# A change to a kernel

A Trainium2 kernel in raw Bass. Each change is traced through the code before it is run; then its result is given, and at the end why.

## The inputs

From the reference program:

~~~python
kernel_name = 'mk_adaln_d2_jaxref_r8_2eeb36'
~~~

The reference program's inputs, by name, type and shape:

~~~text
L0_attn_x: float32 [16, 512, 128]
L0_attn_Wq: float32 [128, 512]
L0_attn_Wk: float32 [128, 512]
L0_attn_Wv: float32 [128, 512]
L0_attn_Wout: float32 [512, 128]
L0_attn_bout: float32 [128]
L0_ffn_w_gate: float32 [128, 8]
L0_ffn_w_expert: float32 [128, 128]
L0_ffn_b_expert: float32 [128]
L0_c: float32 [16, 128]
L0_wmod: float32 [128, 768]
L1_attn_Wq: float32 [128, 128]
L1_attn_Wk: float32 [128, 128]
L1_attn_Wv: float32 [128, 128]
L1_attn_bias_table: float32 [255, 16]
L1_attn_ln_gamma: float32 [128]
L1_attn_ln_beta: float32 [128]
L1_ffn_w_router: float32 [128, 8]
L1_ffn_w_gating: float32 [128, 8]
L1_ffn_w_gate: float32 [8, 128, 512]
L1_ffn_w_up: float32 [8, 128, 512]
L1_ffn_w_down: float32 [8, 512, 128]
L1_c: float32 [16, 128]
L1_wmod: float32 [128, 768]
~~~

## The kernel

This version passes the check below. Parts that the changes do not touch are left out, as marked.

~~~python
import numpy as np
import concourse.bass as bass
from concourse import mybir
from concourse.alu_op_type import AluOpType as ALU
from contextlib import ExitStack
F32 = mybir.dt.float32
F32R = mybir.dt.float32r
I32 = mybir.dt.int32
ACT = mybir.ActivationFunctionType
X = mybir.AxisListType.X
B, S, D = 16, 512, 128
P = 128
NC = S // P
EPS = 1e-5
H0, DH0 = 8, 64
PAIRS = H0 // 2
E0, CAP = 8, 100
SCALE0 = DH0 ** -0.5
H1 = 16
DH1 = D // H1
G, HG = 4, 4
QR = HG * DH1
SCALE1 = D ** -0.5
TAB = 255
E1, FF = 8, 512
FC = FF // P
TEMP = 0.1
# ... lines 28 to 44 stand in the diff
            steps.append(("mt0", p + 1))
        steps.append(("pv0", p, NC - 1))
    return steps + [("z0", PAIRS - 1)]
def attention1_steps():
    steps = [("proj1", 0)] + [("max1", 0, k) for k in (0, 1)] + [("v1",)]
    steps += [("max1", 0, k) for k in (2, 3, 4)] + [("proj1", 1)]
    steps += [("max1", 0, k) for k in (5, 6, 7)] + [("tv",), ("mt1", 0)]
    for g in range(G):
        for jc in range(NC):
            steps.append(("sc1", g, jc, 0))
            if jc:
                steps.append(("pv1", g, jc - 1))
            if g + 1 < G:
                steps.append(("max1", g + 1, 2 * jc))
            steps.append(("sc1", g, jc, 1))
            if g + 1 < G:
                steps.append(("max1", g + 1, 2 * jc + 1))
            if jc == 1 and 0 < g < G - 1:
                steps.append(("nat", g - 1))
        if g + 2 < G:
            steps.append(("proj1", g + 2))
        if g + 1 < G:
            steps.append(("mt1", g + 1))
        steps.append(("pv1", g, NC - 1))
        if g == G - 1:
            steps.append(("nat", g - 1))
        steps.append(("d1", g))
    return steps + [("nat", G - 1)]
def mixture_steps():
    steps = []
    for n in range(NF + 2):
        if n < NF:
            steps.append(("gu", n))
        if n >= 2:
            steps.append(("down", n - 2))
    return steps
# ... lines 81 to 98 stand in the diff
        steps.append(s)
        steps += AFTER.get(s, [])
        for _ in range(CHUNKS.get(s, 0)):
# ... lines 102 to 108 stand in the diff
UNITS = {"gates": 1, "ht": 1, "v0": 1, "proj0": 1, "max0": 1, "mt0": 1, "sc0": 1, "z0": 1, "out0": 1,
         "gate0": 1, "pos": 1, "v1": 1, "tv": 1, "proj1": 1, "max1": 1, "mt1": 1, "sc1": 1, "d1": 1,
         "nat": 1, "route": 1, "gu": 1}
class Phase:
    def __init__(self, steps, a, f):
        self.steps, self.a, self.f = steps, a, f
        using = [s for s in steps if s[0] in UNITS]
        first = -len(using) % NU
        self.slot, self.before, last = {}, {}, [None] * NU
        for n, s in enumerate(using):
            u = (first + n) % NU
            self.slot[s], self.before[s], last[u] = u, last[u], s
        self.last = last
    def of(self, *s):
        return self.f if s in F_SET else self.a
class Signal:
    def __init__(self, sem, per, base=0):
        self.sem, self.per, self.base = sem, per, base
    def wait(self, eng, batch, n=0):
        assert -self.per <= n < self.per
        if isinstance(batch, int) and batch * self.per + n + 1 <= 0:
            return
        eng.wait_ge(self.sem, batch * self.per + (n + 1 + self.base))
class Chain:
    def __init__(self, sem, per):
        self.sem, self.per, self.n = sem, per, 0
    def start(self):
        self.n = 0
    def link(self, ins):
        self.n += 1
        ins.then_inc(self.sem, 1)
    def wait(self, eng, batch):
        eng.wait_ge(self.sem, batch * self.per + self.n)
    def end(self):
        assert self.n == self.per, (self.sem, self.n)
def build_program(nc, x, cT, wmod, wqkv0, wout0, bout0, wg0, we0, be0, wqk1, wv1T, table, t_last,
                  gamma, beta, wr1, wgu1, wd1, out):
    ctx = ExitStack()
    with ctx:
# ... lines 148 to 154 left out
        wo = sb("wo", [P, PAIRS, D])
# ... lines 156 to 159 left out
        w1 = sb("w1", [P, 2, 2, G, 3, QR], F32R)
# ... lines 161 to 165 left out
        wgu = sb("wgu", [P, E1, 2, FF])
# ... lines 167 to 182 left out
        gates = sb("gates", [P, 4, D])
# ... lines 184 to 188 left out
        nrm = sb("nrm", [P, NC, D])
# ... lines 190 to 192 left out
        xres = sb("xres", [P, NC, D])
# ... lines 194 to 196 left out
        PS = sb("PS", [P, 2, S])
        oT = sb("oT", [P, PAIRS, S])
        att = sb("att", [P, NC, D])
# ... lines 200 to 204 left out
        sc4 = sb("sc4", [P, 8, NC])
        cs = sb("cs", [P, NC, E0])
        oh = sb("oh", [P, NC, E0])
        tv = sb("tv", [P, D])
        ks = sb("ks", [96, S], F32R)
        rz1 = sb("rz1", [P, NC, HG])
        g1 = sb("g1", [P, D])
        fT = sb("fT", [P, 2, S], F32R)
        xf = sb("xf", [P, NC, D])
        gbf = sb("gbf", [P, D])
        cw = sb("cw", [P, NC, E1])
        hs = sb("hs", [P, 4, S])
        acc = sb("acc", [P, NC, D])
        ws = sb("ws", [P, 2, 2, 2, FF // 2], F32R)
        V1 = V[:, :, :].rearrange("p c (h m) -> p c h m", h=H1)
        X1 = [qk[:, i, 0, 0, :] for i in range(2)]
        K1 = [qk[:, i, 2:4, :, :].rearrange("p a b n -> p (a b) n") for i in range(2)]
# ... lines 222 to 228 stand in the diff
        stage = Pt[:, :, :, :].rearrange("p a b n -> p (a b n)")
        raw0 = stage[:, 0:1536]
        rawm = stage[:, 1536:2560].rearrange("p (a b) -> p a b", a=8)
        raw1 = stage[:, 2560:2816].rearrange("p (a b) -> p a b", a=2)
        rawt = stage[0:H1, 2816:3200]
        craw = stage[:, 3200:3200 + 2 * B].rearrange("p (a b) -> p a b", a=2)
        cth = stage[:, 3232:3232 + 2 * B].rearrange("p (a b) -> p a b", a=2)
        t0 = stage[0:H1, 3264:3265]
        tabx = nc.dram_tensor("tabx", (H1, 384), F32).ap()
        ring = [ctx.enter_context(nc.psum_tensor(f"ring{u}", [P, 2, S], F32)) for u in range(NU)]
        O = ctx.enter_context(nc.psum_tensor("O", [P, S], F32))
        Y = ctx.enter_context(nc.psum_tensor("Y", [P, NC, D], F32))
        s_wq = sem("loaded_w0")
# ... lines 242 to 244 left out
        s_ffn = sem("loaded_ffn")
# ... lines 246 to 260 left out
        proj0_ps = signal("proj0_ps", PAIRS)
        max0_ps = signal("max0_ps", 4 * PAIRS)
        mt0_ps = signal("mt0_ps", PAIRS)
        sc0_ps = signal("sc0_ps", NC * PAIRS)
        pv0_ps = signal("pv0_ps", NC * PAIRS)
        z0_ps = signal("z0_ps", PAIRS)
# ... lines 267 to 271 left out
        proj1_ps = signal("proj1_ps", G)
        max1_ps = signal("max1_ps", 8 * G)
        mt1_ps = signal("mt1_ps", G)
        sc1_ps = signal("sc1_ps", 2 * NC * G)
        pv1_ps = signal("pv1_ps", NC * G)
        d1_ps = signal("d1_ps", G)
        nat_ps = signal("nat_ps", G)
        route_ps = signal("route_ps", 1)
        gu_ps = signal("gu_ps", NF)
        down_ps = signal("down_ps", NF)
# ... lines 282 to 286 left out
        hi0_up = signal("hi0_up", 4 * PAIRS)
        m0_up = signal("m0_up", PAIRS)
        p0_up = signal("p0_up", NC * PAIRS)
        oc0_up = signal("oc0_up", PAIRS)
# ... lines 291 to 293 left out
        hi1_up = signal("hi1_up", 2 * G)
        m1_up = signal("m1_up", G)
        p1_up = signal("p1_up", 2 * NC * G)
        ot1_up = signal("ot1_up", 2 * G)
        er_up = signal("er_up", 2)
        wshi_up = signal("wshi_up", 2 * E1)
        th_up = signal("th_up", NF)
        gates_up = signal("gates_up", 1)
# ... lines 302 to 307 left out
        lo0_up = signal("lo0_up", 4 * PAIRS)
        max0_up = signal("max0_up", 4 * PAIRS)
        rz0_up = signal("rz0_up", PAIRS)
        o0_up = signal("o0_up", PAIRS)
# ... lines 312 to 315 left out
        y0_up = signal("y0_up", 1)
        lo1_up = signal("lo1_up", 2 * G)
        max1_up = signal("max1_up", 8 * G)
        att_up = signal("att_up", G)
# ... lines 320 to 322 left out
        hs_up = signal("hs_up", NF)
# ... lines 324 to 326 left out
        dve_f = Chain(sem("vector_f"), NF + 20)
# ... lines 328 to 332 left out
        ps0_up = signal("ps0_up", 3 * PAIRS)
        ones1_up = signal("ones1_up", 1)
        vt_up = signal("vt_up", 1)
        km_up = signal("km_up", HG * G)
# ... lines 337 to 339 left out
        ws_up = signal("ws_up", 2 * E1)
        pool_a = Chain(sem("pool_a"), 2)
        hold_a = Chain(sem("pool_hold_a"), 8)
        hold_f = Chain(sem("pool_hold_f"), 1)
        x_in = signal("x_in", 16)
        dup0 = [[signal(f"dup0_{i}{h}", 32 * PAIRS // 2) for h in range(2)] for i in range(2)]
        stored = signal("stored", 16, 16)
        def freed_by(s):
            k = s[0]
            if k == "gates":
                return gates_up, 0
            if k == "ht":
                return {0: (hhi_up, 0), 1: (h32_up, 1), 2: (hhi_up, 1), 3: (hhif_up, 0)}[s[1]]
            if k == "v0":
                return v0_up, s[1]
            if k == "proj0":
                return lo0_up, 4 * s[1] + 3
            if k == "max0":
                return max0_up, 4 * s[1] + s[2]
            if k == "mt0":
                return m0_up, s[1]
            if k == "sc0":
                return p0_up, NC * s[1] + s[2]
            if k == "z0":
                return rz0_up, s[1]
            if k == "out0":
                return ga0_up, 0
            if k == "gate0":
                return y0_up, 0
            if k == "pos":
                return kept_up, 0
            if k == "v1":
                return v1_up, 0
            if k == "tv":
                return tv_up, 0
            if k == "proj1":
                return lo1_up, 2 * s[1] + 1
            if k == "max1":
                return max1_up, 8 * s[1] + s[2]
            if k == "mt1":
                return m1_up, s[1]
            if k == "sc1":
# ... lines 382 to 386 left out
            if k == "route":
# ... lines 388 to 390 left out
        last = Phase(F_STEPS, None, B - 1)
        def run(eng, parts, chains=()):
            def walk(phase):
                for c in chains:
                    c.start()
                for s in phase.steps:
                    if s[0] in parts:
                        parts[s[0]](phase, *s[1:])
            walk(first)
            with eng.Fori(1, B) as t:
                walk(Phase(LOOP_STEPS, t, t - 1))
            walk(last)
# ... lines 403 to 409 stand in the diff
        @block.sync
        def _(sp):
            xv = x.rearrange("b (c p) d -> b p c d", p=P)
            ov = out.rearrange("b (c p) d -> b p c d", p=P)
            sp.dma_start(xin[:, :, :], xv[0]).then_inc(x_in.sem, 16)
            sp.dma_start(craw, cT).then_inc(s_mod, 16)
            sp.dma_start(rawm.rearrange("p (l k) d -> p l k d", l=2)[:, :, 0:2, :],
                         wmod[:, :, 0:2, :]).then_inc(s_mod, 16)
            sp.dma_start(rawm.rearrange("p (l k) d -> p l k d", l=2)[:, :, 2:4, :],
                         wmod[:, :, 3:5, :]).then_inc(s_mod, 16)
            for k in range(2):
                sp.dma_start(wgate[:, :, k, :], wmod[:, :, 2 + 3 * k, :]).then_inc(s_mod, 16)
# ... lines 422 to 432 left out
            sp.dma_start(wgu[:, :, :, :], wgu1).then_inc(s_ffn, 16)
            sp.dma_start(wd[:, :, :, :], wd1).then_inc(s_ffn, 16)
# ... lines 435 to 446 left out
            def proj0(ph, p):
                t, i = ph.a, p % 2
                for h in range(2):
                    r, o = (slice(0, 64), slice(64, 128)) if h == 0 else (slice(64, 128), slice(0, 64))
                    hi0_up.wait(sp, t, 4 * p + h)
                    sp.dma_start(as32(qk[0:64, i, 2, h, :]), as32(qk[r, i, 0, h, :])
                                 ).then_inc(dup0[i][h].sem, 16)
                    hi0_up.wait(sp, t, 4 * p + 2 + h)
                    sp.dma_start(as32(qk[o, i, 1, h, :]), as32(qk[r, i, 1, h, :])
                                 ).then_inc(dup0[i][h].sem, 16)
            def down(ph, n):
                if n == NF - 1:
                    fout_up.wait(sp, ph.f, 0)
                    sp.dma_start(ov[ph.f], acc[:, :, :]).then_inc(stored.sem, 16)
            run(sp, {"load": load, "proj0": proj0, "down": down})
            sp.wait_ge(stored.sem, 16 * (B + 1))
        @block.gpsimd
        def _(pool):
# ... lines 465 to 470 left out
            pool.affine_select(out=upper[:, :], in_=upper[:, :], compare_op=ALU.is_ge, fill=0.0,
                               base=0, pattern=[[1, P]], channel_multiplier=-1).then_inc(s_gconst, 1)
            for qd in range(3):
                for lo in (True, False):
                    mk = mask[QR * qd:QR * qd + QR, :]
                    pool.affine_select(out=mk, in_=mk, compare_op=ALU.is_ge, fill=0.0,
# ... lines 477 to 484 left out
            def hold(chain, batch):
                if chain.n or (chain is hold_a and not isinstance(batch, int)):
                    chain.wait(pool, batch)
                k = int(chain is hold_f)
                chain.link(pool.tensor_tensor(idle[0:1, k:k + 1], neghalf[0:1, 0:1], neghalf[0:1, 0:1],
                                              ALU.mult))
            def keep(ph):
                fout_up.wait(pool, ph.f, -1)
                hold(hold_f, ph.f)
                pool.tensor_copy(gbf[:, :], gates[:, 3, :]).then_inc(gbf_up.sem, 1)
                pool.tensor_copy(modf[:, :], modb[:, 6:8]).then_inc(gbf_up.sem, 1)
            def mod(ph):
# ... lines 497 to 502 left out
                hold(hold_a, ph.a)
# ... lines 504 to 506 left out
            def sel(ph):
                for i in range(2):
                    sc1_ps.wait(pool, ph.a, -9 if i == 0 else -1)
                    hold(hold_a, ph.a)
                    pool.tensor_copy(qk[0:96, i, 3, :, :], ident[0:96, 64:66].unsqueeze(2)
                                     .broadcast_to([96, 2, S])).then_inc(sel_up.sem, 1)
            def xp(ph):
                t = ph.a
                gates_up.wait(pool, t, 0)
# ... lines 516 to 519 left out
                pool.tensor_tensor(gbo[:, :], gates[:, 0, :], bo[:, :], ALU.mult).then_inc(pool_a.sem, 1)
                pool_a.n += 1
                pool_a.wait(pool, t)
                pool.tensor_tensor(xres[:, :, :], xin[:, :, :], gbo[:, :].unsqueeze(1).broadcast_to([P, NC, D]),
                                   ALU.add).then_inc(xp_up.sem, 1)
            def ln(ph, n):
# ... lines 526 to 528 left out
            def pv0(ph, p, jc):
                t = ph.a
                if jc == 0:
                    return
                p0_up.wait(pool, t, NC * p + jc)
                if jc == 1:
                    if p:
                        z0_ps.wait(pool, t, p - 1)
                    pool.tensor_tensor(PS[:, :, :], Pt[:, 0, :, :], Pt[:, 1, :, :], ALU.add
                                       ).then_inc(ps0_up.sem, 1)
                else:
                    ps0_up.wait(pool, t, 3 * p + jc - 2)
                    pool.tensor_tensor(PS[:, :, :], PS[:, :, :], Pt[:, jc, :, :], ALU.add
                                       ).then_inc(ps0_up.sem, 1)
            def out0(ph):
                out0_ps.wait(pool, ph.a)
                hold(hold_a, ph.a)
                pool.memset(V1[:, :, :, DH1:], 1.0).then_inc(ones1_up.sem, 1)
            def v1(ph):
                t = ph.a
                v1_up.wait(pool, t)
                pool.tensor_tensor(vt.rearrange("p c (h m) -> p c h m", h=H1), V1[:, :, :, 0:DH1],
                                   t254[:, :, :].unsqueeze(1).broadcast_to([P, NC, H1, DH1]),
                                   ALU.mult).then_inc(vt_up.sem, 1)
            def tv_step(ph):
                t = ph.a
                pool.tensor_tensor(g1[:, :], gates[:, 2, :], gam[:, :], ALU.mult).then_inc(g1_up.sem, 1)
                pool.tensor_tensor(gbo[:, :], gates[:, 2, :], bet[:, :], ALU.mult).then_inc(pool_a.sem, 1)
                pool_a.n += 1
                pool_a.wait(pool, t)
                nrm_up.wait(pool, t, 2)
                pool.tensor_tensor(xres[:, :, :], xres[:, :, :],
                                   gbo[:, :].unsqueeze(1).broadcast_to([P, NC, D]), ALU.add
                                   ).then_inc(xb_up.sem, 1)
            def proj1(ph, g):
                t = ph.a
                lo1_up.wait(pool, t, 2 * g + 1)
                hold(hold_a, ph.a)
                for h in range(HG):
                    pool.tensor_scalar(K1[g % 2][0:96, h, :], as32(ks[:, :]), mask[:, h:h + 1], 1.0,
                                       ALU.mult, ALU.mult).then_inc(km_up.sem, 1)
# ... lines 570 to 581 stand in the diff
                pool.tensor_copy(K1[i][96:128, :, :],
                                 ident[96:128, 96:96 + HG].unsqueeze(2).broadcast_to([32, HG, S])
# ... lines 584 to 590 stand in the diff
            act.wait_ge(s_mod, 80)
            act.activation(cth, craw, TANH, scale=0.5).then_inc(s_th, 1)
            def ht(ph, l):
                t = ph.a
                u = unit(ph, "ht", l)
                if l == 3:
                    htf_ps.wait(act, ph.f)
                    gbf_up.wait(act, ph.f, 1)
                    s, c = modf[:, 0:1], modf[:, 1:2]
                    act.activation(fh, u[:, 0, :], ID, bias=s, scale=c).then_inc(h32f_up.sem, 1)
                    act.activation(fT[:, 0, :], u[:, 0, :], ID, bias=s, scale=c).then_inc(hhif_up.sem, 1)
                    return
                ht_ps.wait(act, t, l)
# ... lines 604 to 610 left out
            def v0(ph, i):
# ... lines 612 to 614 left out
                act.activation(V[:, 2 * i:2 * i + 2, :], unit(ph, "v0", i)[:, :, :], COPY).then_inc(v0_up.sem, 1)
            def proj0(ph, p):
                proj0_ps.wait(act, ph.a, p)
                u, i = unit(ph, "proj0", p), p % 2
# ... lines 619 to 621 left out
                        act.activation(qk[r, i, k, h, :], u[r, k, :], COPY).then_inc(hi0_up.sem, 1)
            def mt0(ph, p):
                mt0_ps.wait(act, ph.a, p)
                u = unit(ph, "mt0", p)
                act.activation(qk[64:66, p % 2, 2, :, :], u[0:2, 0, :].unsqueeze(1).broadcast_to([2, 2, S]),
                               COPY).then_inc(m0_up.sem, 1)
            def sc0(ph, p, jc):
                t = ph.a
                sc0_ps.wait(act, t, NC * p + jc)
                if p == 0:
                    pv1_ps.wait(act, t, -1)
                else:
                    pv0_ps.wait(act, t, NC * (p - 1) + jc)
                    ps0_up.wait(act, t, 3 * (p - 1) + max(jc - 1, 0))
                act.activation(Pt[:, jc, :, :], unit(ph, "sc0", p, jc)[:, :, :], EXP,
                               scale=SCALE0).then_inc(p0_up.sem, 1)
            def z0(ph, p):
                pv0_ps.wait(act, ph.a, NC * p + NC - 1)
                nat_ps.wait(act, ph.a, -1)
                act.activation(oT[:, p, :], O[:, :], COPY).then_inc(oc0_up.sem, 1)
            def gate0(ph):
                d0_up.wait(act, ph.a)
                act.activation(sm2[:, :, 0, :], sm[:, :, 0, :], EXP).then_inc(e0_up.sem, 1)
            def v1(ph):
                v1_ps.wait(act, ph.a)
                u = unit(ph, "v1")
                act.activation(V1[:, :, :, 0:DH1], u[:, 0, :].rearrange("p (c h m) -> p c h m", c=NC, h=H1),
                               COPY).then_inc(v1_up.sem, 1)
            def tv_step(ph):
                tv_ps.wait(act, ph.a)
                act.activation(tv[:, :], unit(ph, "tv")[:, 0, 0:D], COPY).then_inc(tv_up.sem, 1)
            def proj1(ph, g):
                t = ph.a
                proj1_ps.wait(act, t, g)
                u = unit(ph, "proj1", g)
# ... lines 657 to 660 left out
            def mt1(ph, g):
                mt1_ps.wait(act, ph.a, g)
                act.activation(X1[g % 2][96:100, :], unit(ph, "mt1", g)[0:4, 0, :], COPY).then_inc(m1_up.sem, 1)
            def sc1(ph, g, jc, hp):
                t, n = ph.of("sc1", g, jc, hp), 2 * (NC * g + jc) + hp
                sc1_ps.wait(act, t, n)
                if n >= 4:
                    pv1_ps.wait(act, t, (n - 4) // 2)
                act.activation(Pt[:, n % 4, :, :], unit(ph, "sc1", g, jc, hp)[:, :, :], EXP,
                               scale=SCALE1).then_inc(p1_up.sem, 1)
            def d1(ph, g):
                t = ph.of("d1", g)
                pv1_ps.wait(act, t, NC * g + NC - 1)
# ... lines 674 to 689 stand in the diff
                if n >= 4:
# ... lines 691 to 698 stand in the diff
                    gu_ps.wait(act, f, m - 3)
# ... lines 700 to 706 stand in the diff
            dve.memset(ones[:, :], 1.0).then_inc(s_const, 1)
            dve.memset(acc[:, :, :], 0.0).then_inc(fout_up.sem, 1)
            for i in range(2):
                dve.memset(as32(qk[:, i, :, :, :]), 0.0).then_inc(s_sel, 1)
            dve.wait_ge(s_th, 1)
            dve.scalar_tensor_tensor(cth, cth, 1.0, craw, ALU.add, ALU.mult).then_inc(s_silu, 1)
            dve.wait_ge(s_silu, 1)
            dve.tensor_scalar(sT[:, :, :], cth, 0.5, None, ALU.mult).then_inc(s_silu, 1)
            dve.wait_ge(s_wq, 16)
            dve.tensor_copy(w0[:, 0, :], raw0).then_inc(s_wsp, 1)
            dve.wait_ge(s_wsp, 1)
            dve.tensor_tensor(w0[:, 1, :], raw0, as32(w0[:, 0, :]), ALU.subtract).then_inc(s_wsp, 1)
            dve.wait_ge(s_w1, 16)
            for k in range(2):
                r = raw1[:, k, :].rearrange("p (g m) -> p g m", g=G).unsqueeze(2).broadcast_to([P, G, 3, QR])
                dve.tensor_copy(w1[:, 0, k, :, :, :], r).then_inc(s_wsp, 1)
                dve.wait_ge(s_wsp, 3 + 2 * k)
                dve.tensor_tensor(w1[:, 1, k, :, :, :], r, as32(w1[:, 0, k, :, :, :]), ALU.subtract
                                  ).then_inc(s_wsp, 1)
            dve.wait_ge(s_pm, 1)
            mp = ring[0][:, 0, 0:8 * B].rearrange("p (k b) -> p k b", k=8)
            dve.tensor_copy(modc[:, 0::2, :], mp[:, 0::2, :]).then_inc(s_modc, 1)
            dve.tensor_scalar(modc[:, 1::2, :], mp[:, 1::2, :], 1.0, None, ALU.add).then_inc(s_modc, 1)
            dve.wait_ge(s_tabx, 16)
            dve.tensor_copy(t0, rawt[:, P:P + 1]).then_inc(s_init, 1)
            dve.wait_ge(s_init, 1)
            dve.tensor_scalar(rawt[:, P:P + TAB], rawt[:, P:P + TAB], t0, None, ALU.subtract).then_inc(s_tab, 1)
            dve.wait_ge(s_small, 160)
            dve.tensor_copy(t254[:, :, :], tlast[:, :].unsqueeze(2).broadcast_to([P, H1, DH1])).then_inc(s_init, 1)
            A = dve_a
            def gates_step(ph):
                t = ph.a
                gates_ps.wait(dve, t)
# ... lines 740 to 750 stand in the diff
                    t, A, up = ph.a, dve_a, ve_up
                else:
                    t, A, up = ph.f, dve_f, vef_up
                if n == 0:
                    x_in.wait(dve, t, 15)
                src = (xin, xres, xres, att, xf)[n]
                for c in range(NC):
                    i = dve.bn_stats(st[:, c, :], src[:, c, :])
                A.link(i)
                A.wait(dve, t)
                dve.tensor_copy(ve[0:1, 0:1], st[0:1, 0, 0:1])
                for c in range(NC):
                    i = dve.bn_aggr(mv[:, c, :], st[:, c, :])
                A.link(i)
                A.wait(dve, t)
                dve.tensor_scalar(ve[:, :], mv[:, :, 1], EPS, None, ALU.add).then_inc(up.sem, 1)
            def lnb(ph, n):
                src, to = (xin, xres, xres, att, xf)[n], nrm if n < 3 else fn
                t, back, done = (ph.a, rstd_up, nrm_up) if n < 3 else (ph.f, rstdf_up, nrmf_up)
                back.wait(dve, t, n % 3)
                for c in range(NC):
                    i = dve.tensor_scalar(to[:, c, :], src[:, c, :], mv[:, c, 0:1], rstd[:, c:c + 1],
                                          ALU.subtract, ALU.mult)
                i.then_inc(done.sem, 1)
            def ht(ph, l):
# ... lines 776 to 778 left out
                if l == 3:
                    hhif_up.wait(dve, ph.f)
                    dve.tensor_tensor(fT[:, 1, :], fh, as32(fT[:, 0, :]), ALU.subtract).then_inc(hlof_up.sem, 1)
                    return
                hhi_up.wait(dve, t, l // 2)
                dve.tensor_tensor(hT[:, 1, :], h32[:, :], as32(hT[:, 0, :]), ALU.subtract
                                  ).then_inc(hlo_up.sem, 1)
            def proj0(ph, p):
                t, i = ph.a, p % 2
                u = unit(ph, "proj0", p)
                for h in range(2):
                    r, o = (slice(0, 64), slice(64, 128)) if h == 0 else (slice(64, 128), slice(0, 64))
                    hi0_up.wait(dve, t, 4 * p + h)
                    dve.tensor_tensor(qk[o, i, 0, h, :], u[r, 0, :], as32(qk[r, i, 0, h, :]), ALU.subtract
                                      ).then_inc(lo0_up.sem, 1)
                for h in range(2):
# ... lines 795 to 798 left out
                    dve.tensor_tensor(qk[0:64, i, 3, h, :], u[r, 1, :], as32(qk[r, i, 1, h, :]), ALU.subtract
                                      ).then_inc(lo0_up.sem, 1)
            def max0(ph, p, k):
                t = ph.a
                h, half = k // 2, k % 2
                max0_ps.wait(dve, t, 4 * p + k)
                dve.tensor_reduce(nm0[:, p % 2, 2 * half:2 * half + 2, h], unit(ph, "max0", p, k)[:, :, :], X,
                                  ALU.max, negate=True).then_inc(max0_up.sem, 1)
            def z0(ph, p):
                t = ph.a
                z0_ps.wait(dve, t, p)
                if p:
                    o0_up.wait(dve, t, p - 1)
                dve.reciprocal(rz0, unit(ph, "z0", p)[:, 0, :]).then_inc(rz0_up.sem, 1)
                rz0_up.wait(dve, t, p)
                oc0_up.wait(dve, t, p)
                dve.tensor_tensor(oT[:, p, :], oT[:, p, :], rz0, ALU.mult
                                  ).then_inc(o0_up.sem, 1)
            def wide(g):
                return g.unsqueeze(1).broadcast_to([P, NC, D])
# ... lines 819 to 824 stand in the diff
                xp_up.wait(dve, t)
                A.link(dve.tensor_tensor(xres[:, :, :], xres[:, :, :], nrm[:, :, :], ALU.add))
                A.wait(dve, t)
            def w8(ap):
                return ap.unsqueeze(2).broadcast_to([P, NC, E0])
            def gate0(ph):
                t = ph.a
                gate0_ps.wait(dve, t)
                lg = unit(ph, "gate0")[:, 0, 0:NC * E0].rearrange("p (c e) -> p c e", c=NC)
                A.link(dve.tensor_reduce(sc4[:, 0, :], lg, X, ALU.max))
                A.wait(dve, t)
                dve.tensor_tensor(sm[:, :, 0, :], lg, w8(sc4[:, 0, :]), ALU.subtract).then_inc(d0_up.sem, 1)
                d0_up.wait(dve, t)
                A.link(dve.scalar_tensor_tensor(sm3[:, :, :], sm[:, :, 0, :], 0.0,
                                                rev[:, :].unsqueeze(1).broadcast_to([P, NC, E0]),
                                                ALU.is_equal, ALU.mult))
                A.wait(dve, t)
                A.link(dve.tensor_reduce(sc4[:, 1, :], sm3[:, :, :], X, ALU.max))
                A.wait(dve, t)
                A.link(dve.tensor_tensor(oh[:, :, :], sm3[:, :, :], w8(sc4[:, 1, :]), ALU.is_equal))
                A.wait(dve, t)
                for c in range(1, NC):
                    i = dve.tensor_tensor(cs[:, c, :], cs[:, c - 1, :], oh[:, c - 1, :], ALU.add)
                    if c < NC - 1:
# ... lines 849 to 854 stand in the diff
                A.link(dve.reciprocal(sc4[:, 3, :], sc4[:, 2, :]))
            def pos(ph):
                t = ph.a
                pos_ps.wait(dve, t)
                ps = unit(ph, "pos")[:, 0, 0:NC * E0].rearrange("p (c e) -> p c e", c=NC)
                dve.scalar_tensor_tensor(sm3[:, :, :], ps, float(CAP), oh[:, :, :], ALU.is_le, ALU.mult
                                         ).then_inc(kept_up.sem, 1)
                A.link(dve.tensor_tensor(cs[:, 0, :], cs[:, NC - 1, :], oh[:, NC - 1, :], ALU.add))
                kept_up.wait(dve, t)
                A.link(dve.tensor_reduce(sc4[:, 4, :], sm3[:, :, :], X, ALU.add))
# ... lines 865 to 877 stand in the diff
                u = unit(ph, "proj1", g)
                hi1_up.wait(dve, t, 2 * g)
                dve.tensor_tensor(X1[g % 2][32:64, :], u[32:64, 0, :], as32(X1[g % 2][32:64, :]), ALU.subtract
                                  ).then_inc(lo1_up.sem, 1)
                hi1_up.wait(dve, t, 2 * g + 1)
                dve.tensor_tensor(ks[64:96, :], u[64:96, 1, :], as32(ks[64:96, :]), ALU.subtract
                                  ).then_inc(lo1_up.sem, 1)
            def max1(ph, g, k):
                t = ph.a
                h, half = k // 2, k % 2
                max1_ps.wait(dve, t, 8 * g + k)
                dve.tensor_reduce(nm1[:, g % 2, 2 * half:2 * half + 2, h], unit(ph, "max1", g, k)[:, :, :], X,
                                  ALU.max, negate=True).then_inc(max1_up.sem, 1)
            def nat(ph, g):
# ... lines 892 to 894 left out
                u = unit(ph, "nat", g)
                o = u[:, 0, :].rearrange("p (c q m) -> p c q m", c=NC, q=HG)
                d = u[:, 1, 0:2 * P].rearrange("p (c q m) -> p c q m", c=2, q=HG)
                a = att[:, :, QR * g:QR * g + QR].rearrange("p c (q m) -> p c q m", q=HG)
                C.link(dve.reciprocal(rz1[:, :, :], o[:, :, :, DH1]))
                C.wait(dve, t)
                C.link(dve.tensor_tensor(a, o[:, :, :, 0:DH1],
                                         rz1[:, :, :].unsqueeze(3).broadcast_to([P, NC, HG, DH1]), ALU.mult))
                C.wait(dve, t)
                dve.tensor_tensor(a[:, 0:2], a[:, 0:2], d[:, :, :, 0:DH1], ALU.add).then_inc(att_up.sem, 1)
                if g == G - 3:
                    C.end()
            def post1(ph):
                f = ph.f
                tv_up.wait(dve, f)
                att_up.wait(dve, f, G - 1)
                dve_f.link(dve.tensor_tensor(att[:, :, :], att[:, :, :], wide(tv[:, :]), ALU.add))
                dve_f.wait(dve, f)
                ln(ph, 3)
            def norm1(ph):
                f, A = ph.f, dve_f
                stored.wait(dve, f, -1)
                lnb(ph, 3)
                nrmf_up.wait(dve, f, 0)
                g1_up.wait(dve, f)
                A.link(dve.tensor_tensor(fn[:, :, :], fn[:, :, :], wide(g1[:, :]), ALU.mult))
                A.wait(dve, f)
                xb_up.wait(dve, f)
                dve.tensor_tensor(xf[:, :, :], fn[:, :, :], xres[:, :, :], ALU.add).then_inc(xf_up.sem, 1)
                xf_up.wait(dve, f)
            def route(ph):
                t, A = ph.f, dve_f
                route_ps.wait(dve, t)
                lg = unit(ph, "route")[:, 0, 0:NC * 2 * E1].rearrange("p (c k e) -> p (c k) e", c=NC, k=2)
                d = sm[:, :, :, :].rearrange("p c k e -> p (c k) e")
                A.link(dve.tensor_reduce(sc4[:, 0:2, :].rearrange("p a c -> p (a c)"), lg, X, ALU.max))
                A.wait(dve, t)
                dve.tensor_tensor(d, lg, sc4[:, 0:2, :].rearrange("p a c -> p (a c)").unsqueeze(2)
                                  .broadcast_to([P, 2 * NC, E1]), ALU.subtract).then_inc(rt_up.sem, 1)
                er_up.wait(dve, t, 1)
                s2 = sc4[:, 2:4, :].rearrange("p a c -> p (a c)")
                A.link(dve.tensor_reduce(s2, sm2[:, :, :, :].rearrange("p c k e -> p (c k) e"), X, ALU.add))
                A.link(dve.tensor_tensor(sm3[:, :, :], sm2[:, :, 0, :], sm2[:, :, 1, :], ALU.mult))
                A.wait(dve, t)
                A.link(dve.reciprocal(s2, s2))
                A.wait(dve, t)
                s2v = s2.rearrange("p (c k) -> p c k", k=2)
                A.link(dve.tensor_tensor(sc4[:, 4, :], s2v[:, :, 0], s2v[:, :, 1], ALU.mult))
                A.wait(dve, t)
                A.link(dve.tensor_tensor(sm3[:, :, :], sm3[:, :, :], w8(sc4[:, 4, :]), ALU.mult))
                A.wait(dve, t)
                A.link(dve.tensor_reduce(sc4[:, 5, :], sm3[:, :, :], X, ALU.add))
                A.wait(dve, t)
                A.link(dve.tensor_scalar(sc4[:, 5, :], sc4[:, 5, :], 1e-9, None, ALU.add))
                A.wait(dve, t)
                A.link(dve.reciprocal(sc4[:, 6, :], sc4[:, 5, :]))
                A.wait(dve, t)
                dve.tensor_tensor(cw[:, :, :], sm3[:, :, :], w8(sc4[:, 6, :]), ALU.mult).then_inc(cw_up.sem, 1)
            def gu(ph, n):
                f = ph.f
                u = unit(ph, "gu", n)
                s = hs[:, n % 4, :]
                th_up.wait(dve, f, n)
                dve_f.link(dve.scalar_tensor_tensor(s, s, 1.0, u[:, 0, :], ALU.add, ALU.mult))
                dve_f.wait(dve, f)
                dve.scalar_tensor_tensor(s, s, 0.5, u[:, 1, :], ALU.mult, ALU.mult).then_inc(hs_up.sem, 1)
            def down(ph, n):
# ... lines 962 to 970 left out
                for c in range(NC):
                    if e == 0:
                        i = dve.tensor_scalar(acc[:, c, :], Y[:, c, :], cw[:, c, e:e + 1], None, ALU.mult)
                    else:
                        i = dve.scalar_tensor_tensor(acc[:, c, :], Y[:, c, :], cw[:, c, e:e + 1], acc[:, c, :],
                                                     ALU.mult, ALU.add)
                i.then_inc(acc_up.sem, 1)
                if e == E1 - 1:
                    acc_up.wait(dve, f, e)
                    dve_f.link(dve.tensor_tensor(acc[:, :, :], acc[:, :, :], wide(gbf[:, :]), ALU.mult))
                    dve_f.wait(dve, f)
                    dve.tensor_tensor(acc[:, :, :], acc[:, :, :], xf[:, :, :], ALU.add).then_inc(fout_up.sem, 1)
                    dve_f.end()
            run(dve, {"gates": gates_step, "ln": ln, "lnb": lnb, "norm1": norm1, "ht": ht, "proj0": proj0, "max0": max0, "z0": z0,
                      "out0": out0, "gate0": gate0, "pos": pos, "proj1": proj1, "max1": max1, "nat": nat,
                      "post1": post1, "route": route, "gu": gu, "down": down}, [dve_a, dve_f])
        @block.tensor
        def _(pe):
# ... lines 989 to 1017 left out
            def gates_step(ph):
                t = ph.a
                u = claim(ph, "gates")
# ... lines 1021 to 1025 left out
            def ht(ph, l):
                u = claim(ph, "ht", l)
# ... lines 1028 to 1031 left out
                src, up = (nrm, ht_ps) if l < 3 else (fn, htf_ps)
# ... lines 1033 to 1035 left out
            def v0(ph, i2):
                t = ph.a
                u = claim(ph, "v0", i2)
# ... lines 1039 to 1044 left out
            def proj0(ph, p):
                t = ph.a
                u = claim(ph, "proj0", p)
# ... lines 1048 to 1052 left out
            def max0(ph, p, k):
                t, b = ph.a, p % 2
                u = claim(ph, "max0", p, k)
                h, half = k // 2, k % 2
                lo0_up.wait(pe, t, 4 * p + h)
                dup0[b][h].wait(pe, t, 32 * (p // 2) + 31)
                for j in range(2):
                    c = 2 * half + j
                    i = mm(u[:, j, :], qk[:, b, 0, h, c * P:(c + 1) * P], qk[:, b, 1, h, :])
                i.then_inc(max0_ps.sem, 1)
            def mt0(ph, p):
                u = claim(ph, "mt0", p)
# ... lines 1065 to 1068 left out
            def sc0(ph, p, jc):
                t, b = ph.a, p % 2
                u = claim(ph, "sc0", p, jc)
# ... lines 1072 to 1080 left out
            def pv0(ph, p, jc):
                t = ph.a
                p0_up.wait(pe, t, NC * p + jc)
                if p == 0:
                    v0_up.wait(pe, t, jc // 2)
                    if jc == 0:
                        ot1_up.wait(pe, t, -2)
                if jc == 0 and p:
                    oc0_up.wait(pe, t, p - 1)
                for h in range(2):
                    i = mm(O[64 * h:64 * h + 64, :], V[:, jc, 128 * p + 64 * h:128 * p + 64 * h + 64],
                           Pt[:, jc, h, :], start=jc == 0, stop=jc == NC - 1)
                i.then_inc(pv0_ps.sem, 1)
            def z0(ph, p):
                t = ph.a
                u = claim(ph, "z0", p)
                ps0_up.wait(pe, t, 3 * p + 2)
                for h in range(2):
                    i = mm(u[64 * h:64 * h + 64, 0, :], ones[:, 0:64], PS[:, h, :])
                i.then_inc(z0_ps.sem, 1)
            def out0(ph):
                t = ph.a
                u = claim(ph, "out0")
                o0_up.wait(pe, t, PAIRS - 1)
                for c in range(NC):
                    for p in range(PAIRS):
                        i = mm(u[:, 0, c * P:(c + 1) * P], oT[:, p, c * P:(c + 1) * P], wo[:, p, :],
                               start=p == 0, stop=p == PAIRS - 1)
                i.then_inc(out0_ps.sem, 1)
            def gate0(ph):
                t = ph.a
                u = claim(ph, "gate0")
# ... lines 1113 to 1119 left out
            def pos(ph):
                t = ph.a
                u = claim(ph, "pos")
# ... lines 1123 to 1126 left out
            def v1(ph):
                u = claim(ph, "v1")
# ... lines 1129 to 1132 left out
            def tv_step(ph):
                u = claim(ph, "tv")
# ... lines 1135 to 1138 left out
            def proj1(ph, g):
                t = ph.a
                u = claim(ph, "proj1", g)
# ... lines 1142 to 1147 left out
            def max1(ph, g, k):
                t, b = ph.a, g % 2
                u = claim(ph, "max1", g, k)
                h, half = k // 2, k % 2
                lo1_up.wait(pe, t, 2 * g)
                km_up.wait(pe, t, HG * g + h)
                for j in range(2):
                    c = 2 * half + j
                    i = mm(u[:, j, :], X1[b][0:96, c * P:(c + 1) * P], K1[b][0:96, h, :])
                i.then_inc(max1_ps.sem, 1)
            def mt1(ph, g):
                u = claim(ph, "mt1", g)
# ... lines 1160 to 1163 left out
            def sc1(ph, g, jc, hp):
                t, b = ph.of("sc1", g, jc, hp), g % 2
                u = claim(ph, "sc1", g, jc, hp)
# ... lines 1167 to 1201 left out
            def route(ph):
                u = claim(ph, "route")
# ... lines 1204 to 1208 left out
            def gu(ph, n):
                f = ph.f
                u = claim(ph, "gu", n)
# ... lines 1212 to 1214 left out
                ws_up.wait(pe, f, n // 2)
                for k in range(2):
                    i = split3(u[:, k, :], ws[:, i2, 0, k, c0:c0 + P], ws[:, i2, 1, k, c0:c0 + P],
# ... lines 1218 to 1228 left out
            run(pe, {"gates": gates_step, "ht": ht, "v0": v0, "proj0": proj0, "max0": max0, "mt0": mt0,
                     "sc0": sc0, "pv0": pv0, "z0": z0, "out0": out0, "gate0": gate0, "pos": pos, "v1": v1,
                     "tv": tv_step, "proj1": proj1, "max1": max1, "mt1": mt1, "sc1": sc1, "pv1": pv1,
                     "d1": d1, "nat": nat, "route": route, "gu": gu, "down": down})
# ... lines 1233 to 1268 left out
~~~

## The check

Each version is built for the chip and then run in the instruction-level simulator with its race detector on. The run must end, and the outputs must be finite and agree with the reference within bounds. A version can fail by a data race, a semaphore race, a deadlock, NaN or inf, wrong values, a read of memory that it has not written, or a refusal by the build. The simulator fills memory that was never written with NaN and refuses most reads of bytes that still belong to an earlier tile.

## Change 1, to the kernel above

~~~diff
--- before.py
+++ after.py
@@ -28,17 +28,19 @@
 NU = 3
 NF = E1 * FC
 def attention0_steps():
-    steps = [("proj0", 0), ("v0", 0), ("v0", 1)] + [("max0", 0, k) for k in range(4)]
-    steps += [("mt0", 0), ("proj0", 1), ("gates",)]
+    steps = [("proj0", 0), ("v0", 0), ("max0", 0, 0), ("max0", 0, 1), ("v0", 1), ("max0", 0, 2),
+             ("max0", 0, 3), ("proj0", 1), ("mt0", 0)]
     for p in range(PAIRS):
         for jc in range(NC):
             steps.append(("sc0", p, jc))
             if p + 1 < PAIRS:
                 steps.append(("max0", p + 1, jc))
-            if jc == 0 and p:
-                steps.append(("z0", p - 1))
             if jc:
                 steps.append(("pv0", p, jc - 1))
+            if jc == 1 and p:
+                steps.append(("z0", p - 1))
+            if jc == 2 and p == PAIRS - 1:
+                steps += [("gates",), ("xp",)]
         if p + 2 < PAIRS:
             steps.append(("proj0", p + 2))
         if p + 1 < PAIRS:
@@ -81,18 +83,19 @@
 ATTENTION1 = attention1_steps()
 CUT = ATTENTION1.index(("sc1", G - 1, 0, 1)) + 1
 A_STEPS = ([("load",), ("mod",), ("ln", 0), ("lnb", 0), ("ht", 0), ("sel",)] + attention0_steps()
-           + [("xp",), ("out0",), ("ln", 1), ("lnb", 1), ("ht", 1), ("gate0",), ("pos",),
+           + [("out0",), ("ln", 1), ("lnb", 1), ("ht", 1), ("gate0",), ("pos",),
               ("ln", 2), ("lnb", 2), ("ht", 2)]
            + ATTENTION1[:CUT])
 NORMS = [("post1",), ("norm1",), ("ln", 4), ("lnb", 4), ("ht", 3), ("route",)]
 F_STEPS = [("keep",)] + ATTENTION1[CUT:] + NORMS + mixture_steps()
 AFTER = {("load",): [("keep",)], ("lnb", 0): ATTENTION1[CUT:-4], ("ht", 0): ATTENTION1[-4:],
-         ("max0", 1, 2): [("post1",)], ("pv0", 1, 0): [("norm1",)], ("pv0", 1, 2): [("ln", 4)],
-         ("pv0", 1, 3): [("lnb", 4)], ("z0", 1): [("ht", 3)], ("pv0", 2, 0): [("route",)]}
+         ("pv0", 0, 2): [("post1",)], ("pv0", 1, 0): [("norm1",)], ("pv0", 1, 2): [("ln", 4)],
+         ("pv0", 1, 3): [("lnb", 4)], ("sc0", 2, 1): [("ht", 3)], ("z0", 1): [("route",)]}
 CHUNKS = {("pv0", 2, 1): 1, ("mt0", 3): 1, ("pv0", 3, 0): 1, ("pv0", 3, 1): 1, ("pv0", 3, 2): 1, ("pv0", 3, 3): 2,
           ("z0", 3): 2, ("out0",): 1, ("ln", 1): 1, ("lnb", 1): 1, ("ht", 1): 1, ("gate0",): 1, ("pos",): 1,
-          ("ln", 2): 1, ("lnb", 2): 1, ("ht", 2): 1, ("proj1", 0): 1, ("mt1", 0): 1}
-CHUNKS.update({("sc1", g, jc, 1): 1 for g in range(G - 1) for jc in range(NC)})
+          ("ln", 2): 1, ("lnb", 2): 1, ("ht", 2): 1, ("proj1", 0): 1, ("max1", 0, 4): 1, ("mt1", 0): 1}
+CHUNKS.update({("max1", g, k): 1 for g in range(1, G) for k in (1, 3, 5, 7)})
+del CHUNKS[("max1", G - 1, 7)]
 def loop_steps():
     steps, rest = [], mixture_steps()
     for s in A_STEPS:
@@ -102,7 +105,10 @@
             steps.append(rest.pop(0))
             if rest[0][0] == "down":
                 steps.append(rest.pop(0))
-    return steps + rest
+        if s == ("max1", G - 1, 7):
+            steps += rest
+    assert not [s for s in rest if s[0] == "gu"]
+    return steps
 LOOP_STEPS = loop_steps()
 F_SET = set(F_STEPS)
 assert len(LOOP_STEPS) == len(A_STEPS) + len(F_STEPS)
@@ -222,7 +228,7 @@
         OT = [oT[:, 0:2, :].rearrange("p a n -> p (a n)")[:, 0:S + 2 * P],
               oT[:, 2:4, :].rearrange("p a n -> p (a n)")[:, 0:S + 2 * P]]
         rz0 = nrm[:, :, :].rearrange("p c d -> p (c d)")
-        half = PS[:, 1, :].rearrange("p (k d) -> p k d", k=4)
+        half = att
         vt = PS[:, 0, :].rearrange("p (c d) -> p c d", c=NC)
         fn = acc
         fh = hs[:, 0, :]
@@ -403,7 +409,7 @@
         def unit(ph, *s):
             return ring[ph.slot[s]]
         def pieces(n):
-            return [m for m in ((0, 2) if n == 0 else (n + 2,)) if m % 2 == 0 and m < NF]
+            return [n + 2] if n and n % 2 == 0 and n + 2 < NF else []
         def as32(ap):
             return ap.bitcast(F32)
         block = ctx.enter_context(nc.Block())
@@ -570,12 +576,16 @@
             def post1(ph):
                 ln(ph, 3)
             def gu(ph, n):
-                f = ph.f
                 for m in pieces(n):
-                    e, q, i = m // 4, (m // 2) % 2, (m // 2) % 2
-                    wshi_up.wait(pool, f, m // 2)
-                    pool.tensor_tensor(ws[:, i, 1, :, :], wgu[:, e, :, q * 256:(q + 1) * 256],
-                                       as32(ws[:, i, 0, :, :]), ALU.subtract).then_inc(ws_up.sem, 1)
+                    lo_parts(ph.f, m)
+            def lo_parts(f, m):
+                e, q, i = m // 4, (m // 2) % 2, (m // 2) % 2
+                wshi_up.wait(pool, f, m // 2)
+                pool.tensor_tensor(ws[:, i, 1, :, :], wgu[:, e, :, q * 256:(q + 1) * 256],
+                                   as32(ws[:, i, 0, :, :]), ALU.subtract).then_inc(ws_up.sem, 1)
+            def norm1(ph):
+                for m in (0, 2):
+                    lo_parts(ph.f, m)
             pool.wait_ge(s_gconst, 21)
             for i in range(2):
                 pool.wait_ge(s_sel, i + 1)
@@ -584,7 +594,8 @@
                                  ).then_inc(s_gconst, 1)
             pool.wait_ge(s_gconst, 23)
             run(pool, {"keep": keep, "mod": mod, "sel": sel, "xp": xp, "ln": ln, "pv0": pv0, "out0": out0, "v1": v1,
-                       "tv": tv_step, "proj1": proj1, "post1": post1, "gu": gu}, [pool_a, hold_a, hold_f])
+                       "tv": tv_step, "proj1": proj1, "post1": post1, "norm1": norm1, "gu": gu},
+                [pool_a, hold_a, hold_f])
         @block.scalar
         def _(act):
             ID, EXP, TANH, COPY = ACT.Identity, ACT.Exp, ACT.Tanh, ACT.Copy
@@ -674,16 +685,16 @@
                 act.activation(OT[g % 2][:, 0:S], O[:, :], COPY).then_inc(ot1_up.sem, 1)
                 d1_ps.wait(act, t, g)
                 act.activation(OT[g % 2][:, S:S + 2 * P], unit(ph, "d1", g)[:, 0, 2 * P - 1::-1], COPY).then_inc(ot1_up.sem, 1)
+            def norm1(ph):
+                act.wait_ge(s_ffn, 32)
+                for m in (0, 2):
+                    hi_parts(ph.f, m)
             def route(ph):
                 rt_up.wait(act, ph.f)
                 act.activation(sm2[:, :, 0, :], sm[:, :, 0, :], EXP).then_inc(er_up.sem, 1)
                 act.activation(sm2[:, :, 1, :], sm[:, :, 1, :], EXP, scale=1.0 / TEMP).then_inc(er_up.sem, 1)
             def gu(ph, n):
                 f = ph.f
-                if n == 0:
-                    act.wait_ge(s_ffn, 32)
-                    for m in pieces(0):
-                        hi_parts(f, m)
                 gu_ps.wait(act, f, n)
                 if n == 0:
                     route_ps.wait(act, f)
@@ -691,8 +702,7 @@
                     down_ps.wait(act, f, n - 4)
                 act.activation(hs[:, n % 4, :], unit(ph, "gu", n)[:, 0, :], TANH, scale=0.5).then_inc(th_up.sem, 1)
                 for m in pieces(n):
-                    if n:
-                        hi_parts(f, m)
+                    hi_parts(f, m)
             def hi_parts(f, m):
                 e, q, i = m // 4, (m // 2) % 2, (m // 2) % 2
                 if m >= 4:
@@ -700,7 +710,7 @@
                     ws_up.wait(act, f, m // 2 - 1)
                 act.activation(ws[:, i, 0, :, :], wgu[:, e, :, q * 256:(q + 1) * 256], COPY
                                ).then_inc(wshi_up.sem, 1)
-            run(act, {"ht": ht, "v0": v0, "proj0": proj0, "mt0": mt0, "sc0": sc0, "z0": z0, "gate0": gate0, "v1": v1,
+            run(act, {"norm1": norm1, "ht": ht, "v0": v0, "proj0": proj0, "mt0": mt0, "sc0": sc0, "z0": z0, "gate0": gate0, "v1": v1,
                       "tv": tv_step, "proj1": proj1, "mt1": mt1, "sc1": sc1, "d1": d1, "route": route, "gu": gu})
         @block.vector
         def _(dve):
@@ -740,11 +750,11 @@
                 xb_up.wait(dve, t, -1)
                 gbf_up.wait(dve, t, -1)
                 gp = unit(ph, "gates")[:, 0, :].rearrange("p (k d) -> p k d", k=4)
-                A.link(dve.tensor_scalar(half, gp, 0.0, 0.5, ALU.is_ge, ALU.subtract))
-                A.wait(dve, t)
-                A.link(dve.scalar_tensor_tensor(gates[:, :, :], half, 4.0, gp, ALU.mult, ALU.mult))
-                A.wait(dve, t)
-                dve.scalar_tensor_tensor(gates[:, :, :], gates[:, :, :], 0.5, half, ALU.max,
+                A.link(dve.tensor_scalar(half[:, :, :], gp, 0.0, 0.5, ALU.is_ge, ALU.subtract))
+                A.wait(dve, t)
+                A.link(dve.scalar_tensor_tensor(gates[:, :, :], half[:, :, :], 4.0, gp, ALU.mult, ALU.mult))
+                A.wait(dve, t)
+                dve.scalar_tensor_tensor(gates[:, :, :], gates[:, :, :], 0.5, half[:, :, :], ALU.max,
                                          ALU.mult).then_inc(gates_up.sem, 1)
             def ln(ph, n):
                 if n < 3:
@@ -819,6 +829,7 @@
             def out0(ph):
                 t = ph.a
                 out0_ps.wait(dve, t)
+                gates_up.wait(dve, t)
                 y = unit(ph, "out0")[:, 0, :].rearrange("p (c d) -> p c d", c=NC)
                 dve.tensor_tensor(nrm[:, :, :], y, wide(gates[:, 0, :]), ALU.mult).then_inc(ga0_up.sem, 1)
                 ga0_up.wait(dve, t)
@@ -849,6 +860,8 @@
                         A.link(i)
                         A.wait(dve, t)
                 i.then_inc(cs_up.sem, 1)
+                y = unit(ph, "gate0")[:, 1, :].rearrange("p (c d) -> p c d", c=NC)
+                dve.tensor_tensor(nrm[:, :, :], y, wide(gates[:, 1, :]), ALU.mult).then_inc(y0_up.sem, 1)
                 e0_up.wait(dve, t)
                 A.link(dve.tensor_reduce(sc4[:, 2, :], sm2[:, :, 0, :], X, ALU.add))
                 A.wait(dve, t)
@@ -865,13 +878,11 @@
                 A.wait(dve, t)
                 A.link(dve.tensor_tensor(sc4[:, 5, :], sc4[:, 4, :], sc4[:, 3, :], ALU.mult))
                 A.wait(dve, t)
-                y = unit(ph, "gate0")[:, 1, :].rearrange("p (c d) -> p c d", c=NC)
-                for c in range(NC):
-                    i = dve.scalar_tensor_tensor(nrm[:, c, :], y[:, c, :], sc4[:, 5, c:c + 1], gates[:, 1, :],
-                                                 ALU.mult, ALU.mult)
-                i.then_inc(y0_up.sem, 1)
                 y0_up.wait(dve, t)
-                A.link(dve.tensor_tensor(xres[:, :, :], xres[:, :, :], nrm[:, :, :], ALU.add))
+                for c in range(NC):
+                    i = dve.scalar_tensor_tensor(xres[:, c, :], nrm[:, c, :], sc4[:, 5, c:c + 1], xres[:, c, :],
+                                                 ALU.mult, ALU.add)
+                A.link(i)
                 A.wait(dve, t)
             def proj1(ph, g):
                 t = ph.a
~~~

### Trace

1. The diff, hunk by hunk.
 - `attention0_steps`: reorders v0, max0, proj0 and mt0. `z0(p-1)` moves from jc 0 to jc 1, behind `pv0(p,0)`. `gates` and `xp` move to p=3, jc=2.
 - `A_STEPS`, `AFTER`, `CHUNKS`: new places for xp, post1, ht3, route and the gu/down pairs.
 - `loop_steps`: the leftover steps go after `("max1", 3, 7)`, with an assert.
 - `half`: now `att` instead of a view of `PS`.
 - `pieces`, GpSimd `lo_parts`/`norm1`, ScalarE `norm1`/`hi_parts`: ws pieces 0 and 2 are prepared in norm1 (ws, wshi_up, ws_up, s_ffn).
 - VectorE gates: `half[:, :, :]`.
 - out0: an added gates_up wait.
 - gate0/pos: the y product goes to nrm in gate0 with y0_up, and pos does the xres update.

2. Does the step list build? `CHUNKS` before the update holds pv0(2,1) 1, mt0(3) 1, pv0(3,0..2) 3, pv0(3,3) 2, z0(3) 2, out0 1, ln1 to pos 5, ln2/lnb2/ht2 3, and proj1(0), max1(0,4), mt1(0) 3, which is 21. The update adds 12 and the `del` removes one, giving 32. NF = 8*4 = 32, so every gu is popped; down30 and down31 remain and are appended after max1(3,7). No chunk key follows that step. All six NORMS are placed by `AFTER`, so the length assert holds.

3. Is `att` free for `half`? The last old reads are lnb(3) in norm1, placed after pv0(1,0); gates comes in p=3. Both run on VectorE, with `nrmf_up.wait` between. nat(0) writes att later, after out0's `gates_up.wait(dve, t)`, and the third gates op, the last reader of half, carries gates_up. This closes.

4. ws pieces. `pieces(n)` gives m = 4..30 for n = 2..28, and norm1 covers 0 and 2, the same set as before. ScalarE overwrites ws slots 0 and 1 at norm1 after its own `gu_ps.wait(act, f, 31)` of the previous batch. GpSimd waits wshi_up. ScalarE waits `s_ffn` 32 before its first wgu read. These are ordered.

5. gate0/pos. nrm was last read by the ht1 transposes, earlier on the PE than gate0's matmuls, and `gate0_ps.wait` covers them. Whether gate0_ps is signalled behind the matmuls of u[:,1] is in lines left out, so nothing rests on it. y0_up still gets one increment per batch, and pos keeps one link for the xres update, so dve_a's total is unchanged.

6. Moved z0. Each engine walks the same list in order, so every wait must point to something its producer reaches without needing the waiter. The PE's pv0 has `if jc == 0 and p: oc0_up.wait(pe, t, p - 1)`. oc0_up has one producer, ScalarE's z0: `act.activation(oT[:, p, :], O[:, :], COPY).then_inc(oc0_up.sem, 1)`. Formerly z0(p-1) stood at jc 0, ahead of pv0(p,0). It now stands behind it: `if jc: steps.append(("pv0", p, jc - 1))`, then `if jc == 1 and p: steps.append(("z0", p - 1))`. The PE therefore waits for a ScalarE instruction of a later step. That works only if nothing in ScalarE's stream before z0(p-1) needs PE work after pv0(p,0).

7. p=1: the list is sc0(1,1), max0(2,1), pv0(1,0), norm1, z0(0). ScalarE runs sc0(1,1), then norm1 (s_ffn and two copies, m < 4, so no gu_ps wait), then z0(0), which waits on pv0_ps of (0,3) and the previous batch's nat_ps. No later PE work is needed, so oc0_up arrives.

8. p=2: sc0(2,1), ht3, max0(3,1), pv0(2,0), z0(1), route. ScalarE's ht3 needs htf_ps, which the PE issues before pv0(2,0). route follows z0(1). This also clears.

9. p=3 in the loop phase, t=1, f=0. `CHUNKS` has `("pv0", 3, 0): 1`, and loop_steps appends the popped entries directly after that step. Earlier chunks are pv0(2,1) with gu0 and mt0(3) with gu1; pv0(3,0) then takes gu2 and down0. The list is sc0(3,0), sc0(3,1), pv0(3,0), gu2, down0, z0(2).
 - ScalarE: after sc0(3,1) comes gu(2), whose first line is `gu_ps.wait(act, f, n)` with n=2, a threshold of 0*32+3 = 3. z0(2) stands behind it.
 - PE: pv0(3,0) waits oc0_up at 1*4+2+1 = 7. Only z0(0) and z0(1) of batch 1 have run, so the value is 4+2 = 6. gu(2), which would bring gu_ps to 3, stands behind this wait.

10. Can anything break the circle? gu_ps at 3 comes only from the PE's third gu; gu0 and gu1 bring it to 2. The seventh oc0_up comes only from ScalarE's z0(2). The Trainium skill says each engine has its own instruction stream and program counter and that ScalarE's queue is strict FIFO, while TensorE's window pulls only weight loads ahead and keeps matmuls in program order. Neither engine can skip its wait. The first phase walks `A_STEPS` without chunks, so batch 0 passes; the stall is in the first loop trip.

11. Remaining places, briefly. xp waits gates_up from an earlier step. GpSimd's pv0(p,1) waits z0_ps(p-1), which the PE issues at jc 1, before it. mt0(0) behind proj0(1) adds no backward wait.

12. Weighing: step 9 is a certain circular wait between the PE's pv0(3,0) and ScalarE's gu(2)/z0(2) on every schedule, in the first loop trip. The unseen gate0_ps placement is only a possibility. The forecast is a deadlock.

Verdict before the run: it deadlocks (chance of passing: 3 in 100).

### Result

The version deadlocked.

~~~text
DeadlockException: Deadlock detected!
simulate(): machine quiescent with 16 timeline(s) still parked — deadlock:
  Core 0: ACT waits for PE, PE waits for ACT.
  The program has branches, so an instruction said to be still to come may never run.
  Core 0: ACT is stuck at I-1137 (Activation, kernel.py:703): gu_ps (Sem139) is 2 and must be >= 3. PE I-4565 (Matmult, kernel.py:1001) adds 1 on each pass of its loop, and PE is stuck in that loop at I-4620; 63 more instructions would add to it.
  Core 0: PE is stuck at I-4620 (Matmult, kernel.py:1001): oc0_up (Sem149) is 6 and must be >= 7. ACT I-1039 (Activation, kernel.py:652) adds 1 on each pass of its loop, and ACT is stuck in that loop at I-1137; 3 more instructions would add to it.
  Core 0: DVE is stuck at I-2336 (TensorScalarPtr, kernel.py:969): th_up (Sem159) is 2 and must be >= 3. ACT I-1105 (Activation, kernel.py:703) adds 1 on each pass of its loop, and ACT is stuck in that loop at I-1137; 63 more instructions would add to it
~~~

## Trying a fix

Steps 9 and 10 found this circle: ACT holds `gu_ps` at 2 short of 3 in gu(2), PE holds `oc0_up` at 6 short of 7 in `pv0(3,0)`, and DVE's `th_up` follows. The repair must put ScalarE's `z0(2)` before gu(2), so the chunk moves behind `z0(2)`.

~~~diff
--- before.py
+++ after.py
@@ -92,5 +92,5 @@
          ("pv0", 0, 2): [("post1",)], ("pv0", 1, 0): [("norm1",)], ("pv0", 1, 2): [("ln", 4)],
          ("pv0", 1, 3): [("lnb", 4)], ("sc0", 2, 1): [("ht", 3)], ("z0", 1): [("route",)]}
-CHUNKS = {("pv0", 2, 1): 1, ("mt0", 3): 1, ("pv0", 3, 0): 1, ("pv0", 3, 1): 1, ("pv0", 3, 2): 1, ("pv0", 3, 3): 2,
+CHUNKS = {("pv0", 2, 1): 1, ("mt0", 3): 1, ("z0", 2): 1, ("pv0", 3, 1): 1, ("pv0", 3, 2): 1, ("pv0", 3, 3): 2,
           ("z0", 3): 2, ("out0",): 1, ("ln", 1): 1, ("lnb", 1): 1, ("ht", 1): 1, ("gate0",): 1, ("pos",): 1,
           ("ln", 2): 1, ("lnb", 2): 1, ("ht", 2): 1, ("proj1", 0): 1, ("max1", 0, 4): 1, ("mt1", 0): 1}
~~~

ScalarE now goes from `sc0(3,1)` to `z0(2)`, whose waits need only earlier PE work, so `oc0_up` reaches 7 and `pv0(3,0)` proceeds before gu(2). The chunk total stays 32. Ring slots of `z0(2)` and gu(2) swap, which `Phase` recomputes. At p=1 and p=2 no chunk stands in that gap. The remaining risk is the earlier read of `u[:, 1]` in gate0, whose signal is in left-out lines, and other faults the stall hid. Chance of passing: 82 in 100.

The patched version passed the check.

The run confirms the cure: with `("z0", 2): 1` the stall is gone, and no fault showed behind it in the simulator; the patched version was not run on a chip. Only gu(2) and down(0) moved, one step later, so PE work between pv0(3,0) and z0(2) is given up. "The repair must put ScalarE's `z0(2)` before gu(2)" is too strong: a chunk ahead of pv0(3,0), at `("sc0", 3, 1)`, would also break the circle.

## Why change 1 failed

Each engine walks one shared list in order and blocks on its semaphores, so a wait may point to a later step only if the producer reaches it without the waiter; the code gives this. Before the change z0(p-1) stood at jc 0, ahead of pv0(p,0). A chip would hang too: the Trainium skill's PSUM page calls ScalarE's queue strict FIFO and keeps matmuls in program order. The chip was not run.

The trace in hindsight. Step 9 decided it, with step 10 closing the circle. Steps 7 and 8 rightly clear p=1 and p=2, since no gu step lies between pv0(p,0) and z0(p-1) there. Step 2's total of 32 chunks recounts: 21 + 12 - 1, and the program was built.

Step 5 leaves the signalling of `gate0_ps` to left-out lines; the failing run stopped before gate0 of the first loop trip, and the patched version, which has the same gate0 and pos lines, settles that doubt for the check.

To carry over. When a step moves in a list that all engines walk in order, check each wait that now points to a later step: on the producer's engine, neither the awaited instruction nor any step before it may need, directly or through a further engine, work that the waiting engine does only after that wait.
